# A change to a kernel

A Trainium2 kernel in raw Bass. Each change is traced through the code before it is run; then its result is given, and at the end why.

## The inputs

From the reference program:

~~~python
kernel_name = 'mk_cond_seq_d4_seqx_r2_59be19'
~~~

The reference program's inputs, by name, type and shape:

~~~text
x: float32 [2, 2048, 512]
condB_safetyscore: float32 [2]
condB_theta: float32 [2]
condB_phi: float32 [2]
itok_B_34_63: int32 [2]
fside_Bx16xSxS_0: float32 [2, 16, 2048, 2048]
itok_B_0_7: int32 [2]
mask_Bx1xSxS_bk0: bool [2, 1, 2048, 2048]
L0_cond_U: float32 [512, 32]
L0_cond_V: float32 [512, 32]
L0_cond_safety_bias: float32 [512]
L0_cond_gate_w1: float32 [128, 512]
L0_cond_gate_b1: float32 [128]
L0_cond_gate_w2: float32 [1, 128]
L0_cond_gate_b2: float32 [1]
L0_cond_resp_w: float32 [512, 32]
L0_cond_resp_b: float32 [512]
L2_cond_W_ada: float32 [512, 1024]
L2_cond_b_ada: float32 [1024]
L2_cond_Wq: float32 [512, 512]
L2_cond_bq: float32 [512]
L2_cond_Wk: float32 [512, 512]
L2_cond_bk: float32 [512]
L2_cond_Wv: float32 [512, 512]
L2_cond_bv: float32 [512]
L2_cond_Wo: float32 [512, 512]
L2_cond_bo: float32 [512]
L2_cond_W1: float32 [512, 2048]
L2_cond_b1: float32 [2048]
L2_cond_W2: float32 [2048, 512]
L2_cond_b2: float32 [512]
L2_cond_g2: float32 [512]
L2_cond_beta2: float32 [512]
L3_cond_Wi: float32 [8, 512, 2048]
L3_cond_bi: float32 [8, 2048]
L3_cond_Wo: float32 [8, 2048, 512]
L3_cond_bo: float32 [8, 512]
L3_cond_gamma: float32 [8, 512]
L3_cond_beta: float32 [8, 512]
~~~

## The kernel

This version passes the check below. Parts that the changes do not touch are left out, as marked.

~~~python
from contextlib import ExitStack
import concourse.bass as bass
from concourse import mybir
F32 = mybir.dt.float32
F32R = mybir.dt.float32r
BF16 = mybir.dt.bfloat16
U16 = mybir.dt.uint16
U8 = mybir.dt.uint8
I32 = mybir.dt.int32
ACT = mybir.ActivationFunctionType
ALU = mybir.AluOpType
AX = mybir.AxisListType.X
ds = bass.ds
P = 128
B, S, D = 2, 2048, 512
H, DH = 16, 32
R = 32
# ... lines 18 to 20 left out
C = D // P
GT = 4
GTOK = GT * P
NG = TOK // GTOK
GB = NG // B
FC = FF // P
QUARTERS = 4
QF = FF // QUARTERS
PARTS = QF // P
RAWS = 2
HG = 4
NHG = H // HG
# ... lines 33 to 41 left out
class Link:
    def __init__(self, eng, sem, base=0, per=None, at=None):
        self.eng, self.sem, self.n = eng, sem, 0
        self.start = base if at is None else at * per + base
    def __call__(self, ins):
        self.n += 1
        ins.then_inc(self.sem, 1)
        self.eng.wait_ge(self.sem, self.start + self.n)
def planes(ap):
    return ap.bitcast(BF16).rearrange("p (n two) -> p n two", two=2)
class Core:
    def __init__(self, nc):
        self.nc, self.sems = nc, []
    def sem(self, name):
        self.sems.append(self.nc.alloc_semaphore(name=name))
        return self.sems[-1]
# ... lines 58 to 61 left out
    def sb(self, ctx, name, shape, dt=F32):
        return ctx.enter_context(self.nc.sbuf_tensor(name, shape, dt))
    def ps(self, ctx, name, shape, dt=F32):
        return ctx.enter_context(self.nc.psum_tensor(name, shape, dt))
    def dram(self, name, shape, dt=F32):
        return self.nc.dram_tensor(name, shape, dt, kind="Internal").ap()
def load_group(i, keep, eng, g):
    eng.dma_start(keep.x_in[:], i.x.rearrange("b (g t p) d -> (b g) p t d", t=GT, p=P)[g]).then_inc(keep.x_loaded, 16)
def load_weight(keep, pool, n, src):
    pool.dma_start(keep.w_raw[n % 2][:], src.rearrange("(c p) n -> p c n", p=P)).then_inc(keep.w_raw_loaded[n % 2], 16)
def constants(k, i, keep, scr):
    nc = k.nc
    XB = 4
    with ExitStack() as ctx:
        sb = lambda *a: k.sb(ctx, *a)
# ... lines 77 to 99 left out
        z = sb("z", [P, C, B])
        rot_c = sb("rot_c", [P, B, 2, 4])
        nrm = sb("nrm", [P, 2, 2])
        rr = sb("rr", [P, 2])
        prods = sb("prods", [P, C, 2, R])
        dots = sb("dots", [P, 2, R])
# ... lines 106 to 111 stand in the diff
        rtmp = sb("rtmp", [R + 1, D])
        resp_rot = [sb(f"resp_rot{b}", [R + 1, D]) for b in range(B)]
        eye_s = sb("eye_s", [P, P])
        eye_c = sb("eye_c", [P, P])
        prod = sb("prod", [P, D])
        h1 = sb("h1", [P, B])
# ... lines 118 to 121 left out
        pool_mean = [k.ps(ctx, f"mean_ps{b}", [P, D]) for b in range(B)]
        norm_ps = k.ps(ctx, "norm_ps", [P, 2, 1])
        coef_ps = [k.ps(ctx, f"coef_ps{n}", [P, 2, R]) for n in range(2)]
        ada_ps = k.ps(ctx, "ada_ps", [P, 2 * C, B])
        row_ps = [k.ps(ctx, f"row_ps{n}", [P, 512]) for n in range(2)]
# ... lines 127 to 132 left out
        eye_ready, eye_wiped, shifts_set = k.sem("eye_ready"), k.sem("eye_wiped"), k.sem("shifts_set")
        consts_set, mean_tiles, means_ready = k.sem("consts_set"), k.sem("mean_tiles"), k.sem("means_ready")
        dots_ready, coef_ready, nrm_ready = k.sem("dots_ready"), k.sem("coef_ready"), k.sem("nrm_ready")
        own = k.sem("dve_chain")
        angles_ready, sincos_ready, z_ready = (k.sem(n) for n in ("angles_ready", "sincos_ready", "z_ready"))
        h1_ready, gate_ps_ready, gate_ready = k.sem("h1_ready"), k.sem("gate_ps_ready"), k.sem("gate_ready")
        ada_ps_ready, ada_ready, ada_turned, ada_taken, ada_stored, ada_loaded = (
            k.sem(n) for n in ("ada_ps_ready", "ada_ready", "ada_turned", "ada_taken", "ada_stored", "ada_loaded"))
# ... lines 141 to 143 left out
        row = lambda ap: ap.rearrange("(a n) -> a n", a=1)
        bc = lambda ap, n: row(ap).to_broadcast([P, n])
        angle_loads = [
            (step_i[:], bc(i.step, B)),
            (freq[:], i.freq.rearrange("(c p) -> p c", p=P)),
            (angle[:, 0:2], bc(i.theta, B)),
            (angle[:, 2:4], bc(i.phi, B)),
# ... lines 151 to 156 stand in the diff
            (safety_row[R:R + 1, :], row(i.safety_bias)),
            (gate_w1[:], i.gate_w1),
            (gate_b1[:], i.gate_b1.rearrange("(n a) -> n a", a=1)),
            (gate_w2[:], i.gate_w2.rearrange("a n -> n a")),
            (gate_b2[:], bc(i.gate_b2, 1)),
# ... lines 162 to 165 left out
        with nc.Block() as block:
            @block.sync
            def _(sp):
# ... lines 169 to 177 left out
                for w, src in enumerate((i.U, i.V)):
                    sp.dma_start(basis[:, :, w, :], src.rearrange("(c p) r -> p c r", p=P)).then_inc(basis_loaded, 16)
# ... lines 180 to 196 left out
            def _(pool):
                nc.gpsimd.memset(keep.eye[:], 0.0).then_inc(eye_wiped, 1)
                pool.wait_ge(eye_wiped, 1)
                nc.gpsimd.memset(keep.eps5[:], 1e-5).then_inc(shifts_set, 1)
                pool.wait_ge(shifts_set, 1)
                nc.gpsimd.memset(keep.y33[R:R + 1, :], 1.0).then_inc(shifts_set, 1)
                pool.wait_ge(shifts_set, 2)
                nc.gpsimd.memset(shift_t[:, 0:8], 0.0).then_inc(shifts_set, 1)
                pool.wait_ge(shifts_set, 3)
                nc.gpsimd.memset(shift_t[:, 8:16], 0.25).then_inc(shifts_set, 1)
                pool.wait_ge(shifts_set, 4)
                nc.gpsimd.memset(shift_a[:, 0:8], 0.0).then_inc(shifts_set, 1)
# ... lines 209 to 214 stand in the diff
                    pool.dma_start(dst, src, allow_slow_non_contiguous=True).then_inc(angles_loaded, 16)
                pool.dma_start(w_ada[:], i.W_ada.rearrange("(c p) n -> p c n", p=P)).then_inc(w_loaded, 16)
                for dst, src in loads:
                    pool.dma_start(dst, src, allow_slow_non_contiguous=True).then_inc(small_loaded, 16)
                for n, src in enumerate((i.Wq, i.Wk)):
                    load_weight(keep, pool, n, src)
                pool.wait_ge(ada_taken, 1)
                for b in range(B):
                    pool.dma_start(scr.ada[b].rearrange("(f p) -> f p", p=P), ada_t[:, b * P:(b + 1) * P]).then_inc(ada_stored, 16)
                pool.wait_ge(ada_stored, 16 * B)
                for b in range(B):
                    pool.dma_start(keep.ada_row[:, b].rearrange("p h n -> p (h n)"), bc(scr.ada[b], 2 * D)).then_inc(ada_loaded, 16)
                pool.wait_ge(ada_loaded, 16 * B)
            @block.vector
            def _(dve):
                link = Link(dve, own)
                pair = lambda ap: ap.rearrange("p (n two) -> p n two", two=2)
                quad = lambda ap: ap.rearrange("p (n four) -> p n four", four=4)
                nc.vector.memset(ones[:], 1.0).then_inc(consts_set, 1)
                nc.vector.memset(mean_w[:], 1.0 / S).then_inc(consts_set, 1)
                dve.wait_ge(consts_set, 2)
# ... lines 236 to 242 stand in the diff
                    for c in range(2):
                        link(nc.vector.tensor_scalar(angle[:, 4 + 2 * c:6 + 2 * c], step_f[:], freq[:, c:c + 1], None, ALU.mult))
                def whole_turns():
                    link(nc.vector.tensor_copy(angle[:, 8:16], angle[:, 0:8]))
                    link(nc.vector.tensor_scalar(turns[:], angle[:], 1.0 / (2 * PI), None, ALU.mult))
                    link(nc.vector.tensor_tensor(turns[:], turns[:], shift_t[:], ALU.add))
                def round_turns():
                    link(nc.vector.tensor_scalar(turns[:], turns[:], ROUND, None, ALU.add))
                    link(nc.vector.tensor_scalar(turns[:], turns[:], -ROUND, None, ALU.add))
                def reduce_angles():
                    for part in (TWO_PI_A, TWO_PI_B, TWO_PI_C):
                        link(nc.vector.scalar_tensor_tensor(angle[:], turns[:], -part, angle[:], ALU.mult, ALU.add))
# ... lines 255 to 257 left out
                def embed_step():
                    dve.wait_ge(sincos_ready, 3)
                    nc.vector.tensor_tensor(z[:, 0:2].rearrange("p c b -> p (c b)"), sincos[:, 4:8], sig[:, 0:4], ALU.mult).then_inc(z_ready, 1)
                    nc.vector.tensor_tensor(z[:, 2:4].rearrange("p c b -> p (c b)"), sincos[:, 12:16], sig[:, 4:8], ALU.mult).then_inc(z_ready, 1)
                def rotation(*columns):
                    for col in columns:
                        src, sign = 2 * (col // 2), -1.0 if col % 2 else 1.0
                        link(nc.vector.tensor_copy(rot_c[:, :, 0, col], sincos[:, 8 + src:10 + src]))
                        link(nc.vector.tensor_scalar(rot_c[:, :, 1, col], sincos[:, src:src + 2], sign, None, ALU.mult))
                def swap(src, dst):
                    link(nc.vector.tensor_copy(pair(dst[:])[:, :, 0], pair(src[:])[:, :, 1]))
                    link(nc.vector.tensor_copy(pair(dst[:])[:, :, 1], pair(src[:])[:, :, 0]))
                def rotation_of(src, swapped, tmp, dst, n, b):
                    m = src.shape[1] // 4
                    c_of = lambda w: rot_c[0:n, b, w].unsqueeze(1).to_broadcast([n, m, 4])
                    return (lambda: nc.vector.tensor_tensor(quad(tmp[:]), quad(swapped[:]), c_of(1), ALU.mult),
                            lambda: nc.vector.tensor_tensor(quad(dst), quad(src[:]), c_of(0), ALU.mult),
                            lambda: nc.vector.tensor_tensor(dst, dst, tmp[:], ALU.add))
# ... lines 276 to 282 stand in the diff
                                                        op0=ALU.mult, op1=ALU.add, accum_out=h1[:, b:b + 1]))
                def beside(step):
                    if step == 4:
                        multiply_angles()
                    if step == 5:
# ... lines 288 to 309 left out
                    if step == 21:
                        dve.wait_ge(small_loaded, 16 * len(loads))
# ... lines 312 to 322 left out
                    if step == 31:
                        dve.wait_ge(ada_turned, B)
                        nc.vector.tensor_copy(ada_t[:], row_ps[1][0:2 * C, 0:B * P]).then_inc(ada_taken, 1)
                for step in range(R):
# ... lines 327 to 330 left out
                    nc.vector.tensor_tensor(dots[:, :, left], prods[:, 0, :, left], prods[:, 1, :, left], ALU.add).then_inc(dots_ready, 1)
# ... lines 332 to 361 left out
            def _(act):
                for n in range(2):
                    act.sem_inc(m_stored[n], 16)
                def mask_cast(at):
                    act.wait_ge(m_loaded[at % 2], (at // 2) * 16 + 16)
                    act.wait_ge(m_stored[at % 2], (at // 2) * 16 + 16)
                    nc.scalar.activation(mask_bf[at % 2][:], mask_in[at % 2][:].bitcast(U8), ACT.Identity, scale=MASKED).then_inc(m_cast, 1)
                casts = 0
                for step in range(R):
                    act.wait_ge(coef_ready, step + 1)
                    nc.scalar.activation(nrm[:, step % 2], coef_ps[step % 2][:, :, step], ACT.Sqrt).then_inc(nrm_ready, 1)
# ... lines 373 to 384 left out
                nc.scalar.activation(base_act[:], norm_ps[:, :, 0], ACT.Sigmoid, bias=gate_b2[:]).then_inc(gate_ready, 1)
# ... lines 386 to 388 left out
            def _(pe):
                mm = nc.tensor.matmul
                def half_column(f, half):
                    for c in (2 * half, 2 * half + 1):
                        last = mm(ada_ps[:, f, :], w_ada[:, c, f * P:(f + 1) * P], z[:, c, :], start=(c == 0), stop=(c == C - 1))
                    if f == 2 * C - 1 and half:
                        last.then_inc(ada_ps_ready, 1)
                pe.wait_ge(consts_set, 2)
                def mean_product(at):
                    b, ends = at // (R // B), at % (R // B) == R // B - 1
                    pe.wait_ge(x_loaded[at % XB], (at // XB) * 16 + 16)
                    mm(pool_mean[b][:], mean_w[:], x_in[:, at % XB], start=(at % (R // B) == 0), stop=ends).then_inc(mean_tiles, 1)
                    if ends:
                        pe.wait_ge(mean_tiles, at + 1)
                        pe.sem_inc(means_ready, 1)
                for step in range(R):
                    n, left = step % 2, slice(step, R)
                    pe.wait_ge(dots_ready, step + 1)
                    mm(coef_ps[n][:, :, left], ones[:], dots[:, :, left], start=True, stop=True).then_inc(coef_ready, 1)
                    mean_product(step)
                    if 13 <= step < 13 + 4 * C:
                        if step == 13:
                            pe.wait_ge(z_ready, 2)
                            pe.wait_ge(w_loaded, 16)
                        half_column((step - 13) // 2, (step - 13) % 2)
# ... lines 414 to 420 stand in the diff
                        for c in range(C):
                            nc.tensor.transpose(row_ps[0][0:R, c * P:(c + 1) * P], resp_w[:, c, :], keep.eye[:]).then_inc(respt_ready, 1)
                pe.wait_ge(basis_final, 1)
                nc.tensor.transpose(row_ps[1][0:R, 0:R], basis[0:R, 0, 0, :], keep.eye[0:R, 0:R]).then_inc(products_ready, 1)
                for c in range(C):
                    last = mm(coef_ps[0][0:R, 0, 0:R], basis[:, c, 1, :], basis[:, c, 1, :], start=(c == 0), stop=(c == C - 1))
                last.then_inc(products_ready, 1)
                pe.wait_ge(products_taken, 2)
                mm(coef_ps[1][0:R, 0, 0:R], u_t[:], vtv[:], start=True, stop=True).then_inc(m_ready, 1)
                pe.wait_ge(h1_ready, 1)
                mm(norm_ps[:, :, 0], ones[:], h1[:], start=True, stop=True).then_inc(gate_ps_ready, 1)
                pe.wait_ge(m_taken, 1)
                for b in range(B):
                    mm(row_ps[b][0:R, :], m_t[:], resp_rot[b][0:R, :], start=True, stop=True).then_inc(g_ready, 1)
def prepare(k, i, keep, scr):
    nc = k.nc
    with ExitStack() as ctx:
        sb = lambda *a: k.sb(ctx, *a)
        x_in = keep.x_in
        xt = sb("xt", [P, C, GTOK])
        stats, mv = sb("stats1", [P, 6]), sb("mv1", [P, GT, 2])
        std, rstd = sb("std1", [P, GT]), sb("rstd1", [P, GT])
        xn = sb("xn1", [P, GT, D])
        x2 = sb("x2_out", [P, GT, D])
# ... lines 445 to 457 left out
        var_ready, std_ready, own, own_idle, xn_ready = sems("var_ready", "std_ready", "dve_chain", "idle", "xn_ready")
        xnt_turned, t32_ready, t_high, t32_split = sems("xnt_turned", "t32_ready", "t_high", "t32_split")
        x2_scaled, x2_ready, x2_stored = sems("x2_scaled", "x2_ready", "x2_stored")
# ... lines 461 to 464 left out
        def want(eng, sem, count):
            if count > 0:
                eng.wait_ge(sem, count)
        with nc.Block() as block:
            @block.sync
            def _(sp):
                def store_qk(q, j):
                    sp.wait_ge(lo_done, q * NQK + j + 1)
                    dst = (scr.q if j < C else scr.k)[:, (j % C) * P:(j % C + 1) * P, q * GTOK:(q + 1) * GTOK]
# ... lines 474 to 495 left out
            def _(pool):
                def split_weight(n):
                    high, low = (keep.w_hi[:, n], keep.w_lo[:, n]) if n < 3 else (wo_part[0][:], wo_part[1][:])
# ... lines 499 to 502 left out
                def residual(g):
                    for t in range(GT):
                        pool.wait_ge(xn_ready, g * GT + t + 1)
                        if t == 0:
                            want(pool, x2_stored, 16 * g)
                        nc.gpsimd.tensor_tensor(x2[:, t], xn[:, t], keep.ada_row[:, g // GB, 0], ALU.mult).then_inc(x2_scaled, 1)
                        pool.wait_ge(x2_scaled, g * GT + t + 1)
                        nc.gpsimd.tensor_tensor(x2[:, t], x2[:, t], keep.ada_row[:, g // GB, 1], ALU.add).then_inc(x2_ready, 1)
# ... lines 511 to 525 left out
            def _(pe):
                mm = nc.tensor.matmul
                def job(q, j):
# ... lines 529 to 539 left out
                    for c in range(C):
                        for a, w in ((hi, keep.w_hi), (lo, keep.w_hi), (hi, keep.w_lo)):
                            first, end = c == 0 and a is hi and w is keep.w_hi, c == C - 1 and w is keep.w_lo
                            if j < NQK:
                                m = j % C
                                last = mm(at[:], w[:, j // C, c, m * P:(m + 1) * P], a[:, c, :], start=first, stop=end)
                            else:
                                t = j - NQK
                                last = mm(at[:], a[:, c, t * P:(t + 1) * P], w[:, 2, c, :], start=first, stop=end)
                    last.then_inc(job_ready, 1)
                def turn_x(g, t):
# ... lines 551 to 556 left out
                    for c in range(C):
                        last = nc.tensor.transpose(tp[t % 2][:, c * P:(c + 1) * P], x_in[:, t, c * P:(c + 1) * P], keep.eye[:])
                    last.then_inc(xt_turned, 1)
                def project_basis(g):
                    pe.wait_ge(xt_taken, g * GT + GT)
                    for c in range(C):
                        last = mm(yp[0:R, :], keep.basis[:, c, 0, :], xt[:, c, :], start=(c == 0), stop=(c == C - 1))
                    last.then_inc(y_ready, 1)
                def respond(g, t):
# ... lines 566 to 568 left out
                    tok = slice(t * P, (t + 1) * P)
                    mm(x1p[t % 2][:], keep.y33[:, tok], keep.g33[:, g // GB], start=True, stop=False, skip_group_check=True)
                    for c in range(C):
                        last = mm(x1p[t % 2][:, c * P:(c + 1) * P], xt[:, c, tok], keep.rot[:, g // GB],
                                  start=False, stop=(c == C - 1), skip_group_check=True)
                    last.then_inc(x1_ready, 1)
                def turn_xn(g, c):
# ... lines 576 to 581 left out
                    for t in range(GT):
                        last = nc.tensor.transpose(tp[c % 2][:, t * P:(t + 1) * P], xn[:, t, c * P:(c + 1) * P], keep.eye[:])
# ... lines 584 to 614 left out
                def deviation(g, t):
                    act.wait_ge(var_ready, g * GT + t + 1)
                    nc.scalar.activation(std[:, t:t + 1], mv[:, t, 1:2], ACT.Sqrt, bias=keep.eps5[:]).then_inc(std_ready, 1)
                def affine(g, c):
                    act.wait_ge(xnt_turned, g * C + c + 1)
                    want(act, t32_split, g * C + c - 1)
                    nc.scalar.activation(t32[:, c % 2], tp[c % 2][:], ACT.Identity, scale=keep.ada[:, c, g // GB:g // GB + 1],
                                         bias=keep.ada[:, C + c, g // GB:g // GB + 1]).then_inc(t32_ready, 1)
# ... lines 623 to 652 left out
                def normalise(g, t):
                    if t == 0:
                        want(dve, xnt_turned, g * C)
                        want(dve, x2_ready, g * GT)
                    dve.wait_ge(std_ready, g * GT + t + 1)
                    link(nc.vector.reciprocal(rstd[:, t:t + 1], std[:, t:t + 1]))
                    nc.vector.tensor_scalar(xn[:, t], x1p[t % 2][:], mv[:, t, 0:1], rstd[:, t:t + 1], ALU.subtract, ALU.mult).then_inc(xn_ready, 1)
# ... lines 660 to 683 left out
def attend(k, i, keep, scr):
    nc = k.nc
    NB = S // P
# ... lines 687 to 699 left out
    with ExitStack() as ctx:
        sb = lambda *a: k.sb(ctx, *a)
# ... lines 702 to 727 left out
        idle = k.sem("at_idle")
# ... lines 729 to 750 left out
        with nc.Block() as block:
# ... lines 752 to 927 left out
            def _(dve):
# ... lines 929 to 933 left out
                def add(s, t, h, half):
# ... lines 935 to 967 left out
                def normalise(s, t):
                    dve.wait_ge(inv_spread, s + 1)
                    dve.wait_ge(pv_quarter, s * 4 + 4 + 8)
                    dve.wait_ge(ctx_stored[t], (s // 2) * 16 + 16)
                    nc.vector.tensor_tensor(ctx_out[t][:], out_ps[:, 0:P], inv_t[t][:], ALU.mult).then_inc(normed, 1)
# ... lines 973 to 1001 left out
class Weights:
    def __init__(self, nc, pool, keep, n, w1, w2):
        self.nc, self.pool, self.keep, self.n, self.w1, self.w2 = nc, pool, keep, n, w1, w2
# ... lines 1005 to 1013 left out
    def split(self, second, q, part):
        done = (self.n * QUARTERS + q) * PARTS + part
        t = part % RAWS
        if second:
            high, low = (self.keep.w2[w][:, q * PARTS + part, :] for w in range(2))
        else:
            high, low = (self.keep.w1[w][:, part, q * QF:(q + 1) * QF] for w in range(2))
        nth = ((self.n * QUARTERS + q) * 2 + second) * (PARTS // RAWS) + part // RAWS
        self.pool.wait_ge(self.keep.raw_loaded[t], 16 * nth + 16)
        self.nc.gpsimd.tensor_copy(high, self.keep.raw[t][:]).then_inc(self.keep.w_high[second], 1)
        self.pool.wait_ge(self.keep.w_high[second], done + 1)
        self.nc.gpsimd.tensor_tensor(low, self.keep.raw[t][:], high.bitcast(F32), ALU.subtract).then_inc(self.keep.w_ready[second], 1)
# ... lines 1026 to 1034 left out
def expert_weights(nc, pool, i, keep, b):
    e = pool.value_load(keep.expert[0:1, b:b + 1], min_val=0, max_val=E - 1)
    return Weights(nc, pool, keep, 1 + b, lambda q, c: i.Wi[ds(e, 1), c * P:(c + 1) * P, q * QF:(q + 1) * QF].rearrange("a p x -> p (a x)"),
                   lambda q, f: i.We[ds(e, 1), q * QF + f * P:q * QF + (f + 1) * P, :].rearrange("a p x -> p (a x)"))
def mix(k, i, keep, scr):
    nc = k.nc
# ... lines 1041 to 1209 stand in the diff
    with ExitStack() as ctx:
        sb = lambda n, *a: k.sb(ctx, "ff_" + n, *a)
        sem = lambda n: k.sem("ff_" + n)
        ht = [[sb(f"ht{n}{w}", [P, C, GTOK], F32R) for w in range(2)] for n in range(2)]
        h32 = sb("h32", [P, C, GTOK])
# ... lines 1215 to 1218 left out
        sig = [sb(f"sig{n}", [P, GTOK]) for n in range(2)]
        hid = [[sb(f"hid{n}{w}", [P, GTOK], F32R) for w in range(2)] for n in range(2)]
        res = sb("res", [P, GT, D])
        stats, mv = sb("stats", [P, 6]), sb("mv", [P, GT, 2])
        std, rstd, eps12 = sb("std", [P, GT]), sb("rstd", [P, GT]), sb("eps12", [P, 1])
# ... lines 1224 to 1230 left out
        acc_ready, acc_taken, out_ready, out_stored, own, pool_own, var_ready, std_ready, y_ready = (
            sem(n) for n in ("acc_ready", "acc_taken", "out_ready", "out_stored", "dve_chain", "pool_chain", "var_ready", "std_ready", "y_ready"))
        idle, act_idle, idle_v, r_ready, set_up, norm_loaded = (sem(n) for n in ("idle", "act_idle", "dve_idle", "r_ready", "set_up", "norm_loaded"))
        tile_of = lambda ap, g: ap.rearrange("(g t p) d -> g p t d", t=GT, p=P)[ds(g, 1)].rearrange("a p t d -> p (a t) d")
        row = lambda ap: ap.rearrange("(a n) -> a n", a=1)
# ... lines 1236 to 1249 left out
        with nc.Block() as block:
            @block.sync
            def _(sp):
                def load_res(g, ex):
                    sp.dma_start(res[:], tile_of(scr.x4, g - NG) if ex else tile_of(scr.x3, g)).then_inc(res_loaded, 16)
                def load_h(g):
                    sp.wait_ge(x_low, g * C + 2)
                    sp.dma_start(h32[:], scr.ht.rearrange("(c p) n -> p c n", p=P)[:, :, ds(g * GTOK, GTOK)]).then_inc(h_loaded, 16)
# ... lines 1258 to 1306 left out
            def _(pool):
                def residual(g, bias):
                    pool.wait_ge(res_loaded, g * 16 + 16)
                    pool.sem_inc(idle, 1)
                    nc.gpsimd.tensor_tensor(res[:], res[:], bias[:].unsqueeze(1).to_broadcast([P, GT, D]), ALU.add).then_inc(res_ready, 1)
# ... lines 1312 to 1353 left out
            def _(pe):
                mm = nc.tensor.matmul
                quarters = lambda g, ex: (((g - NG) // GB + 1) * QUARTERS) if ex else 0
                def turn(g, t):
                    pe.wait_ge(xs_loaded[t % 2], (g - NG) * 32 + (t // 2) * 16 + 16)
                    pe.wait_ge(x_low, g * GT + t + 1)
                    for c in range(C):
                        last = nc.tensor.transpose(tp[t % 2][:, c * P:(c + 1) * P], xs[t % 2][:, c * P:(c + 1) * P], keep.eye[:])
                    last.then_inc(xs_turned, 1)
                def first(g, n, ex, fc):
# ... lines 1364 to 1369 left out
                    for c in range(C):
                        for a, w in ((0, 0), (1, 0), (0, 1)):
                            m += 1
                            last = mm(fp[fc % 2][:], keep.w1[w][:, c, fc * P:(fc + 1) * P], ht[n][a][:, c, :], start=(m == 1), stop=(m == 3 * C))
                    last.then_inc(hid_ready, 1)
                def second(g, ex, fc):
# ... lines 1376 to 1378 left out
                    for t in range(GT):
                        if fc == 0:
                            pe.wait_ge(acc_taken, g * GT + t + 1)
                        tok = slice(t * P, (t + 1) * P)
# ... lines 1383 to 1406 left out
                def high(g, n, ex, t):
                    if ex:
                        act.wait_ge(xs_turned, (g - NG) * GT + t + 3)
                        nc.scalar.copy(ht[n][0][:, :, t * P:(t + 1) * P], tp[t % 2][:].rearrange("p (c n) -> p c n", c=C)).then_inc(x_high, 1)
                        return
                    act.wait_ge(h_loaded, g * 16 + 16)
                    nc.scalar.copy(ht[n][0][:, t, :], h32[:, t, :]).then_inc(x_high, 1)
# ... lines 1414 to 1422 left out
                def deviations(g):
                    act.wait_ge(var_ready, g - NG + 1)
                    nc.scalar.activation(std[:], mv[:, :, 1], ACT.Sqrt, bias=eps12[:]).then_inc(std_ready, 1)
# ... lines 1426 to 1464 left out
                def low(g, n, ex, t):
                    dve.wait_ge(x_high, g * GT + t + 1)
                    if ex:
                        tok = slice(t * P, (t + 1) * P)
                        nc.vector.tensor_tensor(ht[n][1][:, :, tok], tp[t % 2][:].rearrange("p (c n) -> p c n", c=C),
                                                ht[n][0][:, :, tok].bitcast(F32), ALU.subtract).then_inc(x_low, 1)
                        return
                    nc.vector.tensor_tensor(ht[n][1][:, t, :], h32[:, t, :], ht[n][0][:, t, :].bitcast(F32), ALU.subtract).then_inc(x_low, 1)
# ... lines 1473 to 1500 left out
                def normalise(g, t):
                    nc.vector.tensor_scalar(res[:, t], res[:, t], mv[:, t, 0:1], rstd[:, t:t + 1], ALU.subtract, ALU.mult).then_inc(y_ready, 1)
# ... lines 1503 to 1542 left out
def program(nc, i, out):
    with ExitStack() as outer:
        k = Core(nc)
        scr = Names()
        scr.x2 = k.dram("x2_dram", [TOK, D])
        scr.q = k.dram("q_dram", [2, D, TOK])
        scr.k = k.dram("k_dram", [2, D, TOK])
        scr.v = k.dram("v_dram", [TOK, D])
        scr.mask = k.dram("mask_dram", [TOK, S], BF16)
        scr.ctx_t = k.dram("ctx_dram", [D, TOK])
        scr.x3 = k.dram("x3_dram", [TOK, D])
        scr.x4 = k.dram("x4_dram", [TOK, D])
        scr.ht = k.dram("ht_dram", [D, TOK])
        scr.ada = k.dram("ada_dram", [B, 2 * D])
        scr.wo = k.dram("wo_parts", [2, D, D])
        keep = Names()
        keep.eye = k.sb(outer, "eye", [P, P])
        keep.eps5 = k.sb(outer, "eps5", [P, 1])
        with ExitStack() as front:
            sb = lambda *a: k.sb(front, *a)
            keep.basis = sb("basis", [P, C, 2, R])
            keep.ada = sb("ada", [P, 2 * C, B])
# ... lines 1565 to 1569 left out
            keep.x_in, keep.x_loaded = sb("x_in", [P, GT, D]), nc.alloc_semaphore(name="x_in_loaded")
# ... lines 1571 to 1587 left out
            keep.w_high, keep.w_ready = ([nc.alloc_semaphore(name=f"w{n}_{what}") for n in (1, 2)] for what in ("high", "ready"))
# ... lines 1589 to 1616 left out
~~~

## The check

Each version is built for the chip and then run in the instruction-level simulator with its race detector on. The run must end, and the outputs must be finite and agree with the reference within bounds. A version can fail by a data race, a semaphore race, a deadlock, NaN or inf, wrong values, a read of memory that it has not written, or a refusal by the build. The simulator fills memory that was never written with NaN and refuses most reads of bytes that still belong to an earlier tile. The race detector takes semaphore waits and drains, with what follows from them, as order. Queue order serves between TensorE's matmuls and transposes, except in the row-tile case below; on another engine it does not order a compute instruction's write after an earlier compute instruction's read, whatever the distance. It also counts as data races, when nothing orders them, two engines on one PSUM bank and 32-partition quadrant, reads included; two matmuls from different row tiles of one tiling mode into one bank and quadrant; and two Pool instructions in which different Q7 cores both read or both write the same 16 partitions, the cores being counted from each operand's start partition. A wait on an engine's compute instruction covers its earlier compute instructions. Most reads of SBUF or PSUM bytes last written under another tensor's name are refused, padding included.

## Change 1, to the kernel above

~~~diff
--- before.py
+++ after.py
@@ -106,6 +106,7 @@
         coef = sb("coef", [P, 2, R])
         outer_p = sb("outer_p", [P, C, 2, R])
         ada_t = sb("ada_t", [2 * C, B * P])
+        bo_pad, ada_bo = sb("bo_pad", [P, 2 * C]), sb("ada_bo", [P, 2 * C, B])
         vtv, u_t, m_t = (sb(n, [R, R]) for n in ("vtv", "u_t", "m_t"))
         resp33 = sb("resp33", [R + 1, D])
         resp33s = sb("resp33s", [R + 1, D])
@@ -151,6 +152,7 @@
             (score[:], bc(i.score, B)),
         ]
         loads = [
+            (bo_pad[:, C:2 * C], i.bo.rearrange("(f p) -> p f", p=P)),
             (b_ada_t[:], i.b_ada.rearrange("(f p) -> p f", p=P)),
             (resp_w[:], i.resp_w.rearrange("(c p) r -> p c r", p=P)),
             (resp_row[R:R + 1, :], row(i.resp_b)),
@@ -209,6 +211,8 @@
                 pool.wait_ge(shifts_set, 5)
                 nc.gpsimd.memset(shift_a[:, 8:16], PI / 2).then_inc(shifts_set, 1)
                 pool.wait_ge(shifts_set, 6)
+                nc.gpsimd.memset(bo_pad[:, 0:C], 0.0).then_inc(shifts_set, 1)
+                pool.wait_ge(shifts_set, 7)
                 nc.gpsimd.affine_select(out=keep.eye[:], in_=keep.eye[:], compare_op=ALU.not_equal, fill=1.0,
                                         base=0, pattern=[[-1, P]], channel_multiplier=1).then_inc(eye_ready, 1)
                 for dst, src in angle_loads:
@@ -236,7 +240,7 @@
                 dve.wait_ge(basis_loaded, 32)
                 def multiply_angles():
                     dve.wait_ge(angles_loaded, 16 * len(angle_loads))
-                    dve.wait_ge(shifts_set, 6)
+                    dve.wait_ge(shifts_set, 7)
                     link(nc.vector.tensor_copy(step_f[:], step_i[:]))
                     link(nc.vector.tensor_scalar(step_f[:], step_f[:], 40.0, None, ALU.mult))
                 def place_angles():
@@ -276,7 +280,8 @@
                 def add_ada():
                     dve.wait_ge(ada_ps_ready, 1)
                     link(nc.vector.tensor_tensor(keep.ada[:], ada_ps[:], b_ada_t[:].unsqueeze(2).to_broadcast([P, 2 * C, B]), ALU.add))
-                    nc.vector.tensor_scalar(keep.ada[:, 0:C], keep.ada[:, 0:C], 1.0, None, ALU.add).then_inc(ada_ready, 1)
+                    link(nc.vector.tensor_scalar(keep.ada[:, 0:C], keep.ada[:, 0:C], 1.0, None, ALU.add))
+                    nc.vector.tensor_tensor(ada_bo[:], keep.ada[:], bo_pad[:].unsqueeze(2).to_broadcast([P, 2 * C, B]), ALU.add).then_inc(ada_ready, 1)
                 def pooled(b):
                     dve.wait_ge(means_ready, b + 1)
                     link(nc.vector.tensor_tensor_reduce(out=prod[:], in0=pool_mean[b][:], in1=gate_w1[:], scale=1.0, scalar=0.0,
@@ -414,7 +419,7 @@
                     if step == 30:
                         pe.wait_ge(ada_ready, 1)
                         for b in range(B):
-                            nc.tensor.transpose(row_ps[1][0:2 * C, b * P:(b + 1) * P], keep.ada[:, :, b], keep.eye[:]).then_inc(ada_turned, 1)
+                            nc.tensor.transpose(row_ps[1][0:2 * C, b * P:(b + 1) * P], ada_bo[:, :, b], keep.eye[:]).then_inc(ada_turned, 1)
                     if step == 12:
                         pe.wait_ge(eye_ready, 1)
                         pe.wait_ge(small_loaded, 16 * len(loads))
@@ -1041,169 +1046,184 @@
     with ExitStack() as ctx:
         sb = lambda *a: k.sb(ctx, *a)
         wo = [sb(f"wo{w}", [P, C, D], F32R) for w in range(2)]
-        bo, g2, beta2 = sb("bo", [P, D]), sb("g2", [P, C]), sb("beta2", [P, C])
-        ctx_in = sb("ctx_in", [P, C, GTOK])
+        g2, beta2 = sb("g2", [P, C]), sb("beta2", [P, C])
+        ctx_in = [sb(f"ctx_in{half}", [P, C, 2 * P]) for half in range(2)]
         x2 = [sb(f"x2_in{t}", [P, D]) for t in range(GT)]
         ct = [sb(f"ctx_t{w}", [P, C, GTOK], F32R) for w in range(2)]
         x3, xn = sb("x3_mix", [P, GT, D]), sb("xn2", [P, GT, D])
         stats, mv = sb("stats2", [P, 6]), sb("mv2", [P, GT, 2])
         std, rstd = sb("std2", [P, GT]), sb("rstd2", [P, GT])
         ht = [sb(f"h_out{c}", [P, GTOK]) for c in range(C)]
-        hp = [k.ps(ctx, f"mix_hp{n}", [P, 512]) for n in range(2)]
+        hp = [k.ps(ctx, f"mix_hp{n}", [P, 512]) for n in range(C)]
         op = [k.ps(ctx, f"mix_op{n}", [P, D]) for n in range(GT)]
-        consts_loaded, ctx_loaded = k.sem("mx_consts_loaded"), k.sem("mx_ctx_loaded")
+        wo_loaded, affine_loaded = (k.sem("mx_" + n) for n in ("wo_loaded", "affine_loaded"))
+        ctx_loaded = [k.sem(f"mx_ctx_loaded{half}") for half in range(2)]
         x2_loaded = [k.sem(f"mx_x2_loaded{t}") for t in range(GT)]
-        ct_high, ct_low, wo_ready, x2_ready, x3_ready = (
-            k.sem("mx_" + n) for n in ("ct_high", "ct_low", "wo_ready", "x2_ready", "x3_ready"))
+        ct_high, ct_low, wo_ready, x3_ready = (k.sem("mx_" + n) for n in ("ct_high", "ct_low", "wo_ready", "x3_ready"))
         own, var_ready, std_ready, xn_ready, xn_turned, h_ready, idle = (
             k.sem("mx_" + n) for n in ("dve_chain", "var_ready", "std_ready", "xn_ready", "xn_turned", "h_ready", "idle"))
-        x3_stored, h_stored = k.sem("mx_x3_stored"), [k.sem(f"mx_h_stored{c}") for c in range(C)]
-        row = lambda ap: ap.rearrange("(a n) -> a n", a=1)
-        loads = [(wo[w][:].bitcast(F32), scr.wo[w].rearrange("(c p) n -> p c n", p=P)) for w in range(2)]
-        loads += [(bo[:], row(i.bo).to_broadcast([P, D]))]
-        loads += [(t[:], v.rearrange("(c p) -> p c", p=P)) for t, v in ((g2, i.g2), (beta2, i.beta2))]
-        grouped = lambda ap: ap.rearrange("(g t p) d -> g p t d", t=GT, p=P)
-        tile_of = lambda ap, g: grouped(ap)[ds(g, 1)].rearrange("a p t d -> p (a t) d")
-        def load_ctx(sp, g):
-            sp.dma_start(ctx_in[:], scr.ctx_t.rearrange("(c p) n -> p c n", p=P)[:, :, ds(g * GTOK, GTOK)]).then_inc(ctx_loaded, 16)
-        def load_x2(sp, g, t):
-            sp.dma_start(x2[t][:], scr.x2[ds(g * GTOK + t * P, P), :]).then_inc(x2_loaded[t], 16)
-        def store_x3(sp, g):
-            sp.wait_ge(x3_ready, g * GT + GT)
-            sp.dma_start(tile_of(scr.x3, g), x3[:]).then_inc(x3_stored, 16)
-        def store_h(sp, g):
-            for c in range(C):
-                sp.wait_ge(h_ready, g * C + c + 3)
-                sp.dma_start(scr.ht[c * P:(c + 1) * P, ds(g * GTOK, GTOK)], ht[c][:]).then_inc(h_stored[c], 16)
+        x3_stored, h_stored = [k.sem(f"mx_x3_stored{t}") for t in range(GT)], [k.sem(f"mx_h_stored{c}") for c in range(C)]
+        tok = lambda t: slice(t * P, (t + 1) * P)
+        def want(eng, sem, count):
+            if count > 0:
+                eng.wait_ge(sem, count)
         with nc.Block() as block:
             @block.sync
             def _(sp):
-                load_ctx(sp, 0)
+                def load_ctx(g, half):
+                    want(sp, ct_low, (g - 1) * GT + 2 * half + 2)
+                    at = g * GTOK + half * 2 * P
+                    sp.dma_start(ctx_in[half][:], scr.ctx_t.rearrange("(c p) n -> p c n", p=P)[:, :, at:at + 2 * P]).then_inc(ctx_loaded[half], 16)
+                def load_x2(g, t):
+                    want(sp, x3_ready, (g - 1) * GT + t + 1)
+                    sp.dma_start(x2[t][:], scr.x2[g * GTOK + t * P:g * GTOK + (t + 1) * P, :]).then_inc(x2_loaded[t], 16)
+                def store_x3(g, t):
+                    sp.wait_ge(x3_ready, g * GT + t + 1)
+                    sp.dma_start(scr.x3[g * GTOK + t * P:g * GTOK + (t + 1) * P, :], x3[:, t]).then_inc(x3_stored[t], 16)
+                def store_h(g, c):
+                    sp.wait_ge(h_ready, g * C + c + 1)
+                    sp.dma_start(scr.ht[c * P:(c + 1) * P, g * GTOK:(g + 1) * GTOK], ht[c][:]).then_inc(h_stored[c], 16)
+                load_ctx(0, 0)
+                for w in range(2):
+                    sp.dma_start(wo[w][:].bitcast(F32), scr.wo[w].rearrange("(c p) n -> p c n", p=P)).then_inc(wo_loaded, 16)
+                load_x2(0, 0)
+                load_ctx(0, 1)
+                for t in range(1, GT):
+                    load_x2(0, t)
+                for t, v in ((g2, i.g2), (beta2, i.beta2)):
+                    sp.dma_start(t[:], v.rearrange("(c p) -> p c", p=P), allow_slow_non_contiguous=True).then_inc(affine_loaded, 16)
+                load_ctx(1, 0)
+                load_ctx(1, 1)
+                for g in range(NG):
+                    for t in range(GT):
+                        store_x3(g, t)
+                        if g + 1 < NG:
+                            load_x2(g + 1, t)
+                        if t == 1:
+                            if g:
+                                for c in range(C):
+                                    store_h(g - 1, c)
+                            if g + 2 < NG:
+                                load_ctx(g + 2, 0)
+                    if g + 2 < NG:
+                        load_ctx(g + 2, 1)
+                for c in range(C):
+                    store_h(NG - 1, c)
                 for t in range(GT):
-                    load_x2(sp, 0, t)
-                for dst, src in loads:
-                    sp.dma_start(dst, src, allow_slow_non_contiguous=True).then_inc(consts_loaded, 16)
-                def after(sp, g, more):
-                    if more:
-                        sp.wait_ge(ct_low, g * C + C + 2)
-                        load_ctx(sp, g + 1)
-                        for t in range(GT):
-                            sp.wait_ge(x3_ready, g * GT + t + 1)
-                            load_x2(sp, g + 1, t)
-                    store_x3(sp, g)
-                after(sp, 0, True)
-                with sp.Fori(1, NG - 1) as g:
-                    store_h(sp, g - 1)
-                    after(sp, g, True)
-                store_h(sp, NG - 2)
-                after(sp, NG - 1, False)
-                store_h(sp, NG - 1)
-                sp.wait_ge(x3_stored, 16 * NG + 16)
-                for c in range(C):
-                    sp.wait_ge(h_stored[c], 16 * NG + 16)
+                    sp.wait_ge(x3_stored[t], 16 * NG)
+                    sp.wait_ge(h_stored[t], 16 * NG)
             @block.gpsimd
             def _(pool):
-                def residual(g):
-                    for t in range(GT):
-                        pool.wait_ge(x2_loaded[t], g * 16 + 16)
-                        nc.gpsimd.tensor_tensor(x2[t][:], x2[t][:], bo[:], ALU.add).then_inc(x2_ready, 1)
                 weights = gate_weights(nc, pool, i, keep)
                 pool.dma_start(keep.expert[:], i.expert.rearrange("(a n) -> a n", a=1)).then_inc(keep.expert_loaded, 16)
-                pool.wait_ge(consts_loaded, 16 * len(loads))
                 for q in range(QUARTERS):
-                    residual(2 * q)
                     weights.quarter(0, q)
-                    residual(2 * q + 1)
                     weights.quarter(1, q)
                 pool.wait_ge(keep.expert_loaded, 16)
             @block.tensor
             def _(pe):
                 mm = nc.tensor.matmul
+                def product(g, t):
+                    pe.wait_ge(ct_low, g * GT + t + 1)
+                    want(pe, x3_ready, (g - 1) * GT + t + 1)
+                    n = 0
+                    for c in range(C):
+                        for a, w in ((0, 0), (1, 0), (0, 1)):
+                            n += 1
+                            last = mm(op[t][:], ct[a][:, c, tok(t)], wo[w][:, c, :], start=(n == 1), stop=(n == 3 * C))
+                    last.then_inc(wo_ready, 1)
                 def turn_h(g):
-                    pe.wait_ge(xn_ready, g * GT + GT + 1)
+                    pe.wait_ge(xn_ready, g * GT + GT)
                     for c in range(C):
-                        pe.wait_ge(h_ready, g * C + c + 1)
+                        want(pe, h_ready, (g - 1) * C + c + 1)
                         for t in range(GT):
-                            last = nc.tensor.transpose(hp[c % 2][:, t * P:(t + 1) * P], xn[:, t, c * P:(c + 1) * P], keep.eye[:])
+                            last = nc.tensor.transpose(hp[c][:, tok(t)], xn[:, t, c * P:(c + 1) * P], keep.eye[:])
                         last.then_inc(xn_turned, 1)
-                def product(g):
-                    pe.wait_ge(ct_low, g * C + C + 2)
-                    for t in range(GT):
-                        if not isinstance(g, int) or g:
-                            pe.wait_ge(x3_ready, (g - 1) * GT + t + 1)
-                        tok = slice(t * P, (t + 1) * P)
-                        n = 0
-                        for c in range(C):
-                            for a, w in ((0, 0), (1, 0), (0, 1)):
-                                n += 1
-                                last = mm(op[t][:], ct[a][:, c, tok], wo[w][:, c, :], start=(n == 1), stop=(n == 3 * C))
-                        last.then_inc(wo_ready, 1)
-                pe.wait_ge(consts_loaded, 16 * len(loads))
-                product(0)
-                with pe.Fori(1, NG) as g:
-                    turn_h(g - 1)
-                    product(g)
+                pe.wait_ge(wo_loaded, 32)
+                for g in range(NG):
+                    product(g, 0)
+                    product(g, 1)
+                    if g:
+                        turn_h(g - 1)
+                    product(g, 2)
+                    product(g, 3)
                 turn_h(NG - 1)
             @block.scalar
             def _(act):
-                act.sem_inc(h_ready, 2)
-                for c in range(C):
-                    act.sem_inc(h_stored[c], 16)
-                def high(g):
-                    if not isinstance(g, int) or g:
-                        act.wait_ge(wo_ready, g * GT)
-                    act.wait_ge(ctx_loaded, g * 16 + 16)
-                    for c in range(C):
-                        nc.scalar.copy(ct[0][:, c, :], ctx_in[:, c, :]).then_inc(ct_high, 1)
-                def affine(g):
-                    for c in range(C):
+                def high(g, t):
+                    want(act, wo_ready, (g - 1) * GT + t + 1)
+                    act.wait_ge(ctx_loaded[t // 2], g * 16 + 16)
+                    nc.scalar.copy(ct[0][:, :, tok(t)], ctx_in[t // 2][:, :, tok(t % 2)]).then_inc(ct_high, 1)
+                def affine(g, pieces):
+                    for c in pieces:
                         act.wait_ge(xn_turned, g * C + c + 1)
-                        act.wait_ge(h_stored[c], g * 16 + 16)
-                        nc.scalar.activation(ht[c][:], hp[c % 2][:], ACT.Identity, scale=g2[:, c:c + 1], bias=beta2[:, c:c + 1]).then_inc(h_ready, 1)
-                def deviations(g):
-                    for t in range(GT):
-                        act.wait_ge(var_ready, g * GT + t + 1)
-                        nc.scalar.activation(std[:, t:t + 1], mv[:, t, 1:2], ACT.Sqrt, bias=keep.eps5[:]).then_inc(std_ready, 1)
-                high(0)
-                act.wait_ge(consts_loaded, 16 * len(loads))
-                deviations(0)
-                with act.Fori(1, NG) as g:
-                    high(g)
-                    affine(g - 1)
-                    deviations(g)
-                affine(NG - 1)
+                        want(act, h_stored[c], g * 16)
+                        nc.scalar.activation(ht[c][:], hp[c][:], ACT.Identity, scale=g2[:, c:c + 1], bias=beta2[:, c:c + 1]).then_inc(h_ready, 1)
+                def deviation(g, t):
+                    act.wait_ge(var_ready, g * GT + t + 1)
+                    nc.scalar.activation(std[:, t:t + 1], mv[:, t, 1:2], ACT.Sqrt, bias=keep.eps5[:]).then_inc(std_ready, 1)
+                for t in range(GT):
+                    high(0, t)
+                act.wait_ge(affine_loaded, 32)
+                for g in range(NG):
+                    deviation(g, 0)
+                    if g + 1 < NG:
+                        high(g + 1, 0)
+                    if g:
+                        affine(g - 1, (0, 1))
+                    deviation(g, 1)
+                    if g:
+                        affine(g - 1, (2, 3))
+                    if g + 1 < NG:
+                        high(g + 1, 1)
+                    deviation(g, 2)
+                    deviation(g, 3)
+                    if g + 1 < NG:
+                        high(g + 1, 2)
+                        high(g + 1, 3)
+                affine(NG - 1, range(C))
             @block.vector
             def _(dve):
-                dve.sem_inc(ct_low, 2)
-                dve.sem_inc(xn_ready, 1)
-                dve.sem_inc(x3_stored, 16)
-                def low(g):
-                    for c in range(C):
-                        dve.wait_ge(ct_high, g * C + c + 1)
-                        nc.vector.tensor_tensor(ct[1][:, c, :], ctx_in[:, c, :], ct[0][:, c, :].bitcast(F32), ALU.subtract).then_inc(ct_low, 1)
-                def normalise(g):
-                    link = Link(dve, own, per=2 * GT, at=g)
-                    dve.wait_ge(x3_stored, g * 16 + 16)
-                    if not isinstance(g, int) or g:
-                        dve.wait_ge(xn_turned, g * C)
-                    for t in range(GT + 1):
-                        if t < GT:
-                            dve.wait_ge(wo_ready, g * GT + t + 1)
-                            dve.wait_ge(x2_ready, g * GT + t + 1)
-                            nc.vector.tensor_tensor(x3[:, t], op[t][:], x2[t][:], ALU.add).then_inc(x3_ready, 1)
-                            dve.wait_ge(x3_ready, g * GT + t + 1)
-                            link(nc.vector.bn_stats(stats[:], x3[:, t]))
-                            dve.sem_inc(idle, 1)
-                            nc.vector.bn_aggr(mv[:, t], stats[:]).then_inc(var_ready, 1)
-                        if t:
-                            dve.wait_ge(std_ready, g * GT + t)
-                            link(nc.vector.reciprocal(rstd[:, t - 1:t], std[:, t - 1:t]))
-                            nc.vector.tensor_scalar(xn[:, t - 1], x3[:, t - 1], mv[:, t - 1, 0:1], rstd[:, t - 1:t], ALU.subtract, ALU.mult).then_inc(xn_ready, 1)
-                low(0)
-                normalise(0)
-                with dve.Fori(1, NG) as g:
-                    low(g)
-                    normalise(g)
+                link = Link(dve, own)
+                def low(g, t):
+                    dve.wait_ge(ct_high, g * GT + t + 1)
+                    nc.vector.tensor_tensor(ct[1][:, :, tok(t)], ctx_in[t // 2][:, :, tok(t % 2)], ct[0][:, :, tok(t)].bitcast(F32), ALU.subtract).then_inc(ct_low, 1)
+                def residual(g, t):
+                    want(dve, x3_stored[t], g * 16)
+                    dve.wait_ge(wo_ready, g * GT + t + 1)
+                    dve.wait_ge(x2_loaded[t], g * 16 + 16)
+                    want(dve, var_ready, g * GT + t)
+                    nc.vector.tensor_tensor(x3[:, t], op[t][:], x2[t][:], ALU.add).then_inc(x3_ready, 1)
+                    dve.wait_ge(x3_ready, g * GT + t + 1)
+                    link(nc.vector.bn_stats(stats[:], x3[:, t]))
+                    dve.sem_inc(idle, 1)
+                    nc.vector.bn_aggr(mv[:, t], stats[:]).then_inc(var_ready, 1)
+                def normalise(g, t):
+                    if t == 0:
+                        want(dve, xn_turned, g * C)
+                    dve.wait_ge(std_ready, g * GT + t + 1)
+                    link(nc.vector.reciprocal(rstd[:, t:t + 1], std[:, t:t + 1]))
+                    nc.vector.tensor_scalar(xn[:, t], x3[:, t], mv[:, t, 0:1], rstd[:, t:t + 1], ALU.subtract, ALU.mult).then_inc(xn_ready, 1)
+                for t in range(GT):
+                    low(0, t)
+                for g in range(NG):
+                    more = g + 1 < NG
+                    residual(g, 0)
+                    if more:
+                        low(g + 1, 0)
+                    residual(g, 1)
+                    normalise(g, 0)
+                    normalise(g, 1)
+                    if more:
+                        low(g + 1, 1)
+                    residual(g, 2)
+                    normalise(g, 2)
+                    residual(g, 3)
+                    if more:
+                        low(g + 1, 2)
+                    normalise(g, 3)
+                    if more:
+                        low(g + 1, 3)
 def feeds(k, i, keep, scr, out):
     nc = k.nc
     ALL = 2 * NG
~~~

### Trace

1. The diff in order.
   - `constants`: adds SBUF `bo_pad` [128, 8] and `ada_bo` [128, 8, 2].
   - `loads`: a new DMA into `bo_pad[:, C:2C]`, counted in `small_loaded`.
   - Pool: memset of `bo_pad[:, 0:C]`, raising `shifts_set` to 7.
   - `multiply_angles`: waits for 7 instead of 6.
   - `add_ada`: the +1 is linked, and a third add writes `ada_bo` and raises `ada_ready`.
   - PE step 30: transposes `ada_bo` instead of `keep.ada`.
   - `mix`: `bo`, `x2_ready` and the Pool residual go. `ctx_in` becomes two halves and `hp` four banks. Semaphores are per half and per tile, `Fori` loops become Python loops, and the order on every engine is new.

2. Who writes `bo_pad`? Columns 4..7 come from the DMA and 0..3 from the memset, which are disjoint bytes. The memset precedes the `multiply_angles` wait `shifts_set` 7 at step 4. The DMA is covered by `dve.wait_ge(small_loaded, 16 * len(loads))` at step 21, and `len(loads)` grows with the list. `add_ada` waits `ada_ps_ready`, which PE raises at step 28 (f = 7, half = 1). PE step 12 also waited for all of `small_loaded`. Both halves land before the read.

3. Is `keep.ada` safe to read back? Both writes go through `link`, which waits on `own`. `ada_ready` then fires from the `ada_bo` add. PE waits for it, and it covers the earlier DVE writes. All Pool increments of `shifts_set` are chained by waits, so 7 has one meaning.

4. Is the arithmetic kept? Row h = 1 of `keep.ada_row` is f = 4..7, the shift, and `bo_pad[:, 4 + f]` holds `bo[f*128 + p]`. Pool forms `x2 = xn * ada_row[0] + ada_row[1]`, so x2 now carries `bo`. The q/k/v input uses `keep.ada`, which has no `bo`. In `mix`, x3 = op + x2, the old sum regrouped. The printed lines show no other user of `ada_row`.

5. Space and legality in `mix`. PSUM: `hp` takes 4 × 2 KiB and `op` 4 × 2 KiB, 16 KiB or 8 banks, exactly what the Trainium skill gives per partition. `constants` lists eight PSUM tensors in the same way, in a closed `ExitStack`. SBUF shrinks by the 2 KiB `bo`; `ctx_in` stays 8 KiB. The residual, now DVE, reads one PSUM and one SBUF tensor, which the skill's one-PSUM-input rule permits.

6. Loading of `ctx_in`. With NG = 8 and GT = C = 4, `load_ctx(g, half)` waits `ct_low` 4(g-1)+2·half+2. For (1,0) that is 2, for (1,1) 4, for (7,1) 28. Each is the last `low` reading that half, and `low` waits `ct_high`, so the ACT copy is done too. `ctx_loaded[half]` has only one load in flight, since the next follows the waits on the previous.

7. Reuse of `ct`. `high(g+1, t)` waits `wo_ready` 4g+t+1, so PE has read token slice t. PE had waited for `low(g, t)`, so DVE's read of `ct[0]` is covered. `low(g+1, t)` inherits this through `ct_high`. At g = 0 the wants are t-3, at most 0, and nothing was there to protect.

8. Does queue order alone protect x3 against a DVE read? `residual(g, t)` overwrites `x3[:, t]`, last read by `normalise(g-1, t)`; DVE order is not enough for a write after a read. `want(dve, var_ready, g * GT + t)` is the candidate. For t = 0, g = 1 it waits 4, the `bn_aggr` of (0,3), issued after `normalise(0,0)`, (0,1) and (0,2). At t = 3 the wait is 7, the `bn_aggr` of (1,2), issued after `normalise(0,3)`. The x3 read is closed for every t, and `stats` is freed by the same wait. The DMA reader is closed by `x3_stored[t]` ≥ 16g.

9. The small tiles. `deviation(g, t)` writes `std[:, t]` after `var_ready` 4g+t+1, later in DVE order than `reciprocal(g-1, t)`. `rstd[:, t]` is rewritten after `std_ready`, which follows the same increment and covers the old `tensor_scalar`. `mv[:, t]` is rewritten after DVE passed `std_ready` for (g-1, t), and the `var_ready` wait of step 8 covers its own mean read. `bn_stats` to `bn_aggr` is linked.

10. `xn`, `hp`, `ht`, `op`. `normalise(g, 0)` waits `xn_turned` 4g, all of `turn_h(g-1)`. `turn_h(g)` waits `h_ready` 4(g-1)+c+1 before bank `hp[c]`, so PE and ACT never share it. `affine(g)` waits `h_stored[c]` 16g. `product(g, t)` waits `x3_ready` 4(g-1)+t+1 before writing `op[t]`. The old presets (`h_ready` 2, `h_stored[c]` 16, `ct_low` 2, `xn_ready` 1, `x3_stored` 16) are gone, and all offsets are gone with them.

11. Can the orders deadlock? g = 0: SP issues ctx, wo, x2; ACT makes four highs, DVE four lows, so `load_ctx(1,0)` and (1,1) go out. PE does product(0,0); DVE residual(0,0) then waits low(1,0); ACT deviation(0,0), then high(1,0), needing `wo_ready` 1 and `ctx_loaded[0]` 32: available. Then residual(0,1), deviation(0,1), high(1,1), low(1,1) follow.

12. Middle g = 3. SP at t = 1 needs `h_ready` 12 for `store_h(2)`, from affine(2) after deviation(3,1). Its `xn_turned` comes from turn_h(2), after product(3,1), with `xn_ready` 12 from the end of trip 2. affine(2) needs `h_stored` 32, issued in trip 2. SP then waits `ct_low` 18, low(4,1), whose ctx half was loaded in trip 2; nothing on DVE before it needs SP's later work. `x2_loaded[2]` and `x3_stored[2]` for trip 3 also come from trip 2. After residual(3,3), ACT deviation(3,3) precedes high(4,2), and DVE residual(3,3) precedes low(4,2). No cycle.

13. Last g = 7. No lows remain; SP stores h(6) at t = 1; turn_h(7) waits `xn_ready` 32; affine(7) waits `h_stored` 112; SP stores h(7) and waits 128 on all eight semaphores, 8 stores each.

14. Removed waits. `wo` is read only by PE after `wo_loaded` 32; `g2` and `beta2` only by ACT after `affine_loaded` 32. `x2[t]` is waited by DVE directly and reloaded after `x3_ready`. Pool no longer waits for constants, and its printed weight code reads `keep.raw`, none of them. The inside of `quarter` is left out.

15. Weighing: no fault was found. The riskiest new access is DVE's overwrite of `x3[:, t]` after its own read, closed by `want(dve, var_ready, g * GT + t)`. The forecast is that the version passes; what remains open is only left-out users of changed names.

Verdict before the run: it passes the check (chance of passing: 91 in 100).

### Result

The version passed the check. It also gave the right result on a Trainium2 chip.

## Why change 1 passed

A near version deadlocked:

~~~text
DeadlockException: Deadlock detected!
simulate(): machine quiescent with 12 timeline(s) still parked — deadlock:
  Core 0: SP waits for DVE, DVE waits for ACT, ACT waits for SP.
  The program has branches, so an instruction said to be still to come may never run.
  Core 0: SP is stuck at I-14092 (DMACopy, kernel.py:1082): mx_x3_ready (Sem121) is 5 and must be >= 6. DVE I-15428 (TensorTensor, kernel.py:1195) would add 1, but comes 3 instructions after I-15423, where DVE is stuck; 26 more instructions would add to it.
[cut]
~~~

From that version to this one:

~~~diff
--- before.py
+++ after.py
@@ -1100,11 +1100,12 @@
                         if g + 1 < NG:
                             load_x2(g + 1, t)
-                        if g and t == 1:
-                            for c in range(C):
-                                store_h(g - 1, c)
-                            if g + 1 < NG:
-                                load_ctx(g + 1, 0)
-                    if g and g + 1 < NG:
-                        load_ctx(g + 1, 1)
+                        if t == 1:
+                            if g:
+                                for c in range(C):
+                                    store_h(g - 1, c)
+                            if g + 2 < NG:
+                                load_ctx(g + 2, 0)
+                    if g + 2 < NG:
+                        load_ctx(g + 2, 1)
                 for c in range(C):
                     store_h(NG - 1, c)
~~~

The easiest place to break was the ring between the queues in `mix`. After `residual(g, 0)`, DVE runs `low(g + 1, 0)`. That waits for ACT's `high(g + 1, 0)`, which waits `ctx_loaded[0]` for a load on SP. By the code, that load must not stand behind an SP wait on `residual(g, 1)`.

Here `load_ctx(g + 2, 0)` and `load_ctx(g + 2, 1)` are queued in trip g. The halves for group 2 therefore leave in trip 0, once `ct_low` reaches 6 and 8, before DVE asks for them in trip 1.

The near version queued `load_ctx(g + 1, 0)` at `t == 1` of trip g, after `store_x3(g, 1)`. For g = 1 that store waits `x3_ready` 6. The message shows SP stuck with `mx_x3_ready` at 5, needing 6, and the ring SP, DVE, ACT. Only `residual(1, 0)` of trip 1 had run. DVE was likely parked in `low(2, 0)` and ACT in `high(2, 0)`, waiting `ctx_loaded[0]` 48; the message does not name those two waits. The count agrees: 5 done, the pending one and 26 more make 32 = 8 × 4.

The `x3` overwrite on DVE is a separate risk, closed by `want(dve, var_ready, g * GT + t)`.

The trace in hindsight. The forecast was right. Step 12 decided it: it places the ctx half for trip 3's `low(4, 1)` in trip 2, the fact that the near version lacks. Step 11 covers the start through the two preloads of group 1.

Step 5 is false in "The residual, now DVE": the add of `op[t]` and `x2[t]` into `x3` was already on DVE, and only the bias add left Pool. Step 12's "from affine(2) after deviation(3,1)" holds for the count it names: `h_ready` 12 comes from piece 3, and pieces 2 and 3 follow `deviation(3, 1)`, while 0 and 1 already follow `deviation(3, 0)`. The slip in step 5 does not change the outcome.

Step 14 left the inside of `quarter` open, and step 15 left-out users of changed names; the pass settles both for the simulator, and the chip's right result agrees.

To carry over. When in-order queues are interleaved by hand, check for each prefetch that it is queued ahead of any wait on work that its own consumer holds back, especially in the first trip that the preloads do not cover.
